# A change to a kernel

A Trainium2 kernel in Tile for eight cores. Each change is traced through the code before it is run; then its result is given, and at the end why.

## The inputs

From the reference program:

~~~python
kernel_name = 'mk_seq_postln_d1_jaxref_r8_15ba76'
_drawn_inputs = setup_float32
def setup_float32(seed: int=0):
    np.random.seed(seed)
    _w = jnp.asarray
    def _L0_attn_setup():
        import jax, jax.numpy as jnp
        import numpy as np
        D_MODEL = 256
        N_HEADS = 16
        SEQ_LEN = 256
        BATCH = 2
        BIAS_MAX = 8.0
        def alibi_bias(n_heads, seq_len, dtype):
            pos = jnp.arange(1 - seq_len, 1, dtype=dtype)
            m = jnp.arange(1, n_heads + 1, dtype=dtype) * (BIAS_MAX / n_heads)
            slopes = 1.0 / 2.0 ** m
            return pos[None, :] * slopes[:, None]
        key = jax.random.key(0)
        k1, k2, k3 = jax.random.split(key, 3)
        s = 1.0 / np.sqrt(D_MODEL)
        x = jax.random.normal(k1, (BATCH, SEQ_LEN, D_MODEL), dtype=jnp.float32)
        Wqkv = jax.random.normal(k2, (3 * D_MODEL, D_MODEL), dtype=jnp.float32) * s
        b_qkv = jnp.zeros((3 * D_MODEL,), dtype=jnp.float32)
        Wout = jax.random.normal(k3, (D_MODEL, D_MODEL), dtype=jnp.float32) * s
        b_out = jnp.zeros((D_MODEL,), dtype=jnp.float32)
        return {'x': x, 'Wqkv': Wqkv, 'b_qkv': b_qkv, 'Wout': Wout, 'b_out': b_out}
    _L0_attn_in = _L0_attn_setup()
    def _L0_ffn_setup():
        import jax, jax.numpy as jnp
        import numpy as np
        TOP_K = 8
        key = jax.random.key(0)
        k0, k1, k2, k3, k4 = jax.random.split(key, 5)
        B, S, H = (1, 128, 256)
        E, I = (64, 96)
        return {'hidden_states': jax.random.normal(k0, (B, S, H), dtype=jnp.float32), 'gate_w': jax.random.normal(k1, (E, H), dtype=jnp.float32) * 0.02, 'w1': jax.random.normal(k2, (E, H, I), dtype=jnp.float32) * 0.02, 'w3': jax.random.normal(k3, (E, H, I), dtype=jnp.float32) * 0.02, 'w2': jax.random.normal(k4, (E, I, H), dtype=jnp.float32) * 0.02}
    _L0_ffn_in = _L0_ffn_setup()
    _d = {'L0_attn_x': _L0_attn_in['x'], 'L0_attn_Wqkv': _L0_attn_in['Wqkv'], 'L0_attn_b_qkv': _L0_attn_in['b_qkv'], 'L0_attn_Wout': _L0_attn_in['Wout'], 'L0_attn_b_out': _L0_attn_in['b_out'], 'L0_ffn_gate_w': _L0_ffn_in['gate_w'], 'L0_ffn_w1': _L0_ffn_in['w1'], 'L0_ffn_w3': _L0_ffn_in['w3'], 'L0_ffn_w2': _L0_ffn_in['w2']}
    _x0 = _d['L0_attn_x']
    _d['L0_attn_x'] = jax.random.normal(jax.random.fold_in(jax.random.key(0), 1), (2, 512, 256), dtype=_x0.dtype)
    del _x0
    return _d
def setup_float32(seed=0):
    import zlib
    import numpy as np
    out = dict(_drawn_inputs(seed))
    spreads = {'L0_attn_b_qkv': (0.0, 0.1), 'L0_attn_b_out': (0.0, 0.1)}
    factors = {'L0_ffn_gate_w': 8.0, 'L0_ffn_w1': 8.0, 'L0_ffn_w3': 8.0, 'L0_ffn_w2': 8.0}
    for name, (base, spread) in spreads.items():
        noise = np.random.default_rng([zlib.crc32(name.encode()), seed]).standard_normal(out[name].shape)
        drawn = base * np.exp(spread * noise) if base else spread * noise
        out[name] = jnp.asarray(drawn.astype(out[name].dtype))
    for name, factor in factors.items():
        out[name] = (out[name] * factor).astype(out[name].dtype)
    return out
def setup_inputs():
    return {k: jnp.asarray(v).astype(jnp.bfloat16) for k, v in setup_float32(0).items()}
~~~

## The kernel

This version passes the check below.

~~~python
from contextlib import ExitStack
import numpy as np
import ml_dtypes
from concourse import mybir
import concourse.bass as bass
from concourse.masks import make_identity
AF = mybir.ActivationFunctionType
ALU = mybir.AluOpType
AX = mybir.AxisListType
BF = mybir.dt.bfloat16
F32 = mybir.dt.float32
I32 = mybir.dt.int32
GROUPS = [list(range(8))]
BHEADS = 8
LIM = 67.0
STEP = 8.0
PIECES = [(0, 3), (1, 2)]
BLK = [[(0, 0, 64, 0), (1, 64, 32, 32), (2, 96, 32, 32), (3, 128, 32, 32)], [(0, 0, 64, 0), (1, 64, 64, 0), (2, 128, 32, 32)]]
DIAG = [[0, 128], [64, 128]]
DEN_MIN = float(np.exp(-64.0))
def input_shard_spec():
    r8 = ("core_a", "core_b", "hbm")
    return {
        "L0_attn_x": ("core_a", None, None),
        "L0_ffn_w1": (r8, None, None),
        "L0_ffn_w3": (r8, None, None),
        "L0_ffn_w2": (r8, None, None),
    }
def _consts():
    bf = ml_dtypes.bfloat16
    slopes = 2.0 ** (-0.5 * (np.arange(16) + 1))
    ident = np.eye(128, dtype=np.float32)
    al = np.zeros((128, 512), np.float32)
    k = np.arange(512)
    for rg in range(4):
        for r, row in enumerate([k % 128, k % 128, k - k % 128, k - k % 128, np.ones(512), np.ones(512)]):
            al[32 * rg + r] = row
    vw = np.ones((128, 4, 16), np.float32)
    for h in range(BHEADS, 16):
        for kt in range(4):
            vw[:, kt, h] = np.exp(slopes[h] * (128 * kt + np.arange(128) - 256))
    p = np.arange(128)
    mp = np.stack([0.25 * ((p // 16) % 2 == 0), 0.25 * ((p // 16) % 2 == 1)], axis=1)
    hind = (p[:, None] // 16 == np.arange(8)[None, :]).astype(np.float32)
    thr = np.tile((4 * (LIM + STEP * np.arange(8))) ** 2, (128, 1))
    stp = np.full((128, 8), -STEP)
    stp[:, 7] = -1e30
    first = np.concatenate([ident, mp, hind, thr, stp, vw.reshape(128, 64)], axis=1).astype(bf)
    perj = np.zeros((4, 128, 384), np.float32)
    slow = np.zeros((4, 128, 1024), np.float32)
    for j in range(4):
        ar = np.zeros((128, 4, 128), np.float32)
        pos = np.concatenate([128 * t + j + 4 * np.arange(32) for t in PIECES[0] + PIECES[1]])
        for h in range(16):
            m, rg, pr = h // 8, (h % 8) // 2, h % 2
            s = slopes[h]
            shi = float(np.float32(s).astype(bf))
            slo = float(np.float32(s - shi).astype(bf))
            off = -s * (pos if h < BHEADS else np.full(128, 256))
            ohi = off.astype(np.float32).astype(bf).astype(np.float64)
            olo = off - ohi
            for r, v in enumerate([shi, slo, shi, slo, ohi, olo]):
                ar[32 * rg + r, 2 * m + pr, :] = v
        mask = (p[:, None] <= j + 4 * np.arange(32)[None, :]).astype(np.float32)
        neg = np.tile(-1e30 * (1 - mask.T), (4, 1))
        perj[j] = np.concatenate([ar[:, 0:2].reshape(128, 256), neg], axis=1)
        for pc in range(2):
            pp = pos[64 * pc + p % 64]
            slow[j, :, 512 * pc:512 * pc + 512] = np.where(k[None, :] > pp[:, None], -1e30, k[None, :] - 256.0)
    shi = np.stack([slopes[2 * i + p // 64] for i in range(8)], axis=1)
    slo = shi - shi.astype(np.float32).astype(bf).astype(np.float64)
    slow = np.concatenate([slow, np.tile(np.concatenate([shi, slo, (1 / vw).reshape(128, 64)], axis=1), (4, 1, 1))], axis=2)
    selx = np.zeros((128, 2, 128), np.float32)
    for i in range(4):
        for e in range(8):
            selx[32 * i + e, e // 4] = p // 32 == e % 4
    perm = ident.reshape(128, 4, 32)[:, PIECES[0] + PIECES[1], :].reshape(128, 128)
    return first, np.concatenate([al, perm], axis=1).astype(bf), perj.astype(bf), slow.astype(bf), selx.reshape(128, 256).astype(bf)
def kernel(tc, ins, outs):
    nc = tc.nc
    x = ins["L0_attn_x"]
    wqkv = ins["L0_attn_Wqkv"]
    bqkv = ins["L0_attn_b_qkv"]
    wout = ins["L0_attn_Wout"]
    bout = ins["L0_attn_b_out"]
    gw = ins["L0_ffn_gate_w"]
    w1, w3, w2 = ins["L0_ffn_w1"], ins["L0_ffn_w3"], ins["L0_ffn_w2"]
    out = outs[0]
    c_first, c_al, c_perj, c_slow, c_selx = _consts()
    d_first = nc.inline_tensor(c_first, name="c_first")
    d_al = nc.inline_tensor(c_al, name="c_al")
    d_perj = nc.inline_tensor(c_perj, name="c_perj")
    d_slow = nc.inline_tensor(c_slow, name="c_slow")
    d_selx = nc.inline_tensor(c_selx, name="c_selx")
    ET = mybir.EngineType
    with tc.manual_schedule(engines={ET.PE, ET.Activation, ET.DVE, ET.Pool}), tc.sbuf_pool(name="sb", bufs=1) as sb, tc.sbuf_pool(name="wk", bufs=3) as wk, \
            ExitStack() as tc_stack, ExitStack() as phase:
        psm = tc_stack.enter_context(tc.psum_pool(name="psm", bufs=4))
        pst = phase.enter_context(tc.psum_pool(name="pst", bufs=2))
        def big(shape, dt, name):
            return pst.tile(shape, dt, name=name, tag="big")
        def small(shape, dt, name):
            return psm.tile(shape, dt, name=name, tag="small")
        cst = sb.tile([128, 218], BF, name="cst")
        ident = cst[:, 0:128]
        hind = cst[:, 130:138]
        thr, stp = cst[:, 138:146], cst[:, 146:154]
        vw = cst[:, 154:218].rearrange("p (t h) -> p t h", t=4)
        al = sb.tile([128, 640], BF, name="al")
        wq = sb.tile([128, 6, 256], BF, name="wq")
        xs = sb.tile([128, 4, 256], BF, name="xs")
        xq = sb.tile([128, 256], BF, name="xq")
        cj = sb.tile([128, 384], BF, name="cj")
        ar = cj[:, 0:256].rearrange("p (a c) -> p a c", a=2)
        neg = cj[:, 256:384]
        brow = sb.tile([4, 128], BF, name="brow")
        bvrow = sb.tile([2, 128], BF, name="bvrow")
        wo = sb.tile([128, 2, 256], BF, name="wo")
        bo = sb.tile([128, 256], BF, name="bo")
        gws = sb.tile([64, 256], BF, name="gws")
        w1s = sb.tile([128, 2, 768], BF, name="w1s")
        w3s = sb.tile([128, 2, 768], BF, name="w3s")
        w1p = sb.tile([128, 2, 768], BF, name="w1p")
        w3p = sb.tile([128, 2, 768], BF, name="w3p")
        w2s = sb.tile([128, 6, 256], BF, name="w2s")
        selx = sb.tile([128, 2, 128], BF, name="selx")
        zw = sb.tile([128, 512], BF, name="zw")
        warm = sb.tile([128, 1], F32, name="warm")
        nc.vector.memset(zw[:], 0.0)
        nc.vector.memset(warm[:], 0.0)
        idg = sb.tile([128, 128], BF, name="idg")
        make_identity(nc, idg[:])
        nc.sync.dma_start(out=xs[:], in_=x[0, :, :].rearrange("(a p) f -> p a f", p=128))
        nc.scalar.dma_start(out=wq[:, 2:4, :], in_=wqkv[256:512, :].rearrange("(a p) f -> p a f", p=128))
        nc.scalar.dma_start(out=cst[:], in_=d_first[:, :])
        pid = nc.sync.partition_id()
        j = nc.sync.snap(pid % 4)
        nc.scalar.dma_start(out=wq[:, 0:2, :], in_=wqkv[0:256, :].rearrange("(a p) f -> p a f", p=128))
        nc.sync.dma_start(out=xq[:], in_=x[0, :, :].rearrange("(p j) f -> p j f", j=4)[:, bass.ds(j, 1), :].rearrange("p j f -> p (j f)"))
        nc.sync.dma_start(out=brow[:], in_=bqkv[0:512].rearrange("(a p) -> a p", p=128))
        nc.sync.dma_start(out=al[:], in_=d_al[:, :])
        nc.sync.dma_start(out=cj[:], in_=d_perj[bass.ds(j, 1), :, :].rearrange("o p f -> p (o f)"))
        nc.sync.dma_start(out=wq[:, 4:6, :], in_=wqkv[512:768, :].rearrange("(a p) f -> p a f", p=128))
        nc.scalar.activation(warm[:], warm[:], AF.Exp)
        nc.sync.dma_start(out=wo[:], in_=wout[:, :].rearrange("(a p) f -> p a f", p=128))
        for pr in range(2):
            nc.sync.dma_start(out=bvrow[pr:pr + 1, :].rearrange("o (h d) -> o h d", h=8),
                              in_=bqkv[512:768].rearrange("(o h r d) -> r o h d", o=1, r=2, d=16)[pr])
        nc.sync.dma_start(out=bo[:], in_=bout[:].rearrange("(o f) -> o f", o=1).broadcast_to([128, 256]))
        nc.sync.dma_start(out=gws[:], in_=gw[:, :])
        for kt in range(2):
            nc.sync.dma_start(out=w1s[:, kt, :].rearrange("p (e i) -> p e i", e=8),
                              in_=w1[:, kt * 128:kt * 128 + 128, :].rearrange("e p i -> p e i"))
            nc.sync.dma_start(out=w3s[:, kt, :].rearrange("p (e i) -> p e i", e=8),
                              in_=w3[:, kt * 128:kt * 128 + 128, :].rearrange("e p i -> p e i"))
        nc.sync.dma_start(out=selx[:], in_=d_selx[:, :].rearrange("p (a f) -> p a f", a=2))
        slow = sb.tile([128, 1104], BF, name="slow")
        for mt in range(6):
            hf, b = mt // 3, mt % 3
            nc.sync.dma_start(out=w2s[:, mt, :], in_=w2[4 * hf:4 * hf + 4, 32 * b:32 * b + 32, :])
        nc.sync.dma_start(out=slow[:], in_=d_slow[bass.ds(j, 1), :, :].rearrange("o p f -> p (o f)"))
        wT = sb.tile([128, 2, 768], BF, name="wT")
        xT = sb.tile([128, 2, 512], BF, name="xT")
        xqT = sb.tile([128, 2, 128], BF, name="xqT")
        woP = sb.tile([128, 2, 256], BF, name="woP")
        woX = sb.tile([128, 2, 2, 128], BF, name="woX")
        gwT = sb.tile([128, 2, 64], BF, name="gwT")
        bias = sb.tile([128, 4], F32, name="bias")
        bv = sb.tile([128, 2], F32, name="bv")
        mpf = sb.tile([128, 2], F32, name="mpf")
        va = sb.tile([128, 4, 16, 17], BF, name="va")
        ones = sb.tile([128, 128], BF, name="ones")
        lnc = sb.tile([128, 2], F32, name="lnc")
        cwx = sb.tile([128, 8, 4, 32], BF, name="cwx")
        nc.gpsimd.memset(ones[:], 1.0)
        nc.gpsimd.memset(lnc[:, 0:1], 1e-5)
        nc.gpsimd.memset(lnc[:, 1:2], -0.5)
        nc.gpsimd.tensor_copy(mpf[:], cst[:, 128:130])
        nc.gpsimd.tensor_copy(va[:, :, :, 16:17], vw.unsqueeze(3))
        nc.gpsimd.memset(cwx[:], 0.0)
        wp = small([128, 512], F32, "wp")
        def spin(k, n=512):
            for i in range(k):
                nc.tensor.matmul(wp[:, 0:n], lhsT=zw[:, 0:128], rhs=zw[:, 0:n], start=True, stop=True)
        spin(5)
        def wsec(sec):
            t = small([128, 2, 256], BF, "wtp")
            for kt in range(2):
                for a in range(2):
                    nc.tensor.transpose(t[:, kt, a * 128:a * 128 + 128], wq[:, 2 * sec + a, kt * 128:kt * 128 + 128], idg[:])
            return t
        nc.gpsimd.tensor_copy(woX[:].rearrange("p a r (h d) -> p a r h d", h=8), wo[:].rearrange("p a (h r d) -> p a r h d", r=2, d=16))
        qf = sb.tile([128, 2, 128], BF, name="qf")
        qm = sb.tile([128, 2, 2, 128], BF, name="qm")
        qs = sb.tile([128, 2, 128], BF, name="qs")
        ks = sb.tile([128, 2, 512], BF, name="ks")
        kT = sb.tile([128, 2, 512], BF, name="kT")
        nq = sb.tile([128, 1], BF, name="nq")
        nq1 = sb.tile([1, 1], BF, name="nq1")
        rq = sb.tile([128, 8], F32, name="rq")
        nk = sb.tile([128, 1], F32, name="nk")
        nk2 = sb.tile([128, 1], F32, name="nk2")
        viol = sb.tile([128, 8], BF, name="viol")
        okx = sb.tile([128, 8], F32, name="okx")
        shf = sb.tile([128, 1], F32, name="shf")
        tx = [small([128, 512], BF, "xtp") for kt in range(2)]
        for kt in range(2):
            for a in range(4):
                nc.tensor.transpose(tx[kt][:, a * 128:a * 128 + 128], xs[:, a, kt * 128:kt * 128 + 128], idg[:])
        nc.scalar.activation(xT[:, 0, :], tx[0][:], AF.Copy)
        nc.vector.tensor_copy(xT[:, 1, :], tx[1][:])
        tk = wsec(1)
        nc.vector.tensor_copy(wT[:, :, 256:512], tk[:])
        tq = wsec(0)
        nc.scalar.activation(wT[:, :, 0:256], tq[:], AF.Copy)
        ts2 = small([128, 512], BF, "tsm")
        for kt in range(2):
            nc.tensor.transpose(ts2[:, kt * 128:kt * 128 + 128], xq[:, kt * 128:kt * 128 + 128], idg[:])
        nc.tensor.transpose(ts2[:, 256:260], brow[:, :], cst[0:4, 0:4])
        ts4 = ts2[:, 0:256].rearrange("p (a t q) -> p a t q", a=2, t=4)
        xq4 = xqT[:].rearrange("p a (t q) -> p a t q", t=4)
        nc.vector.tensor_copy(xq4[:, :, 0:2, :], ts4[:, :, 0::3, :])
        nc.vector.tensor_copy(xq4[:, :, 2:4, :], ts4[:, :, 1:3, :])
        nc.vector.tensor_copy(bias[:], ts2[:, 256:260])
        kp = [big([128, 2, 512], F32, "kp")[:, 0, :] for m in range(2)]
        qp = small([128, 2, 128], F32, "qp")
        def kproj(m):
            for kt in range(2):
                nc.tensor.matmul(kp[m], lhsT=wT[:, kt, 256 + m * 128:256 + m * 128 + 128], rhs=xT[:, kt, :], start=kt == 0, stop=kt == 1)
            nc.scalar.activation(kT[:, m, :], kp[m], AF.Identity, bias=bias[:, 2 + m:3 + m])
        kproj(0)
        for m in range(2):
            for kt in range(2):
                nc.tensor.matmul(qp[:, m, :], lhsT=wT[:, kt, m * 128:m * 128 + 128], rhs=xqT[:, kt, :], start=m + kt == 0, stop=kt == 1,
                                 skip_group_check=True)
        kproj(1)
        nc.vector.tensor_tensor(qf[:], qp[:], bias[:, 0:2].unsqueeze(2).broadcast_to([128, 2, 128]), ALU.add)
        nc.vector.tensor_tensor(qs[:], qf[:], qf[:], ALU.mult)
        for pr in range(2):
            nc.scalar.activation(qm[:, :, pr, :], qf[:], AF.Copy, scale=mpf[:, pr:pr + 1])
        tw = small([128, 2, 256], BF, "wtp")
        for pr in range(2):
            for a in range(2):
                nc.tensor.transpose(tw[:, pr, a * 128:a * 128 + 128], woX[:, a, pr, :], ident)
        np_ = small([128, 512], F32, "nrm")
        for m in range(2):
            nc.tensor.matmul(np_[:, 8 * m:8 * m + 8], lhsT=qs[:, m, :], rhs=hind, start=True, stop=True)
        nc.vector.tensor_tensor(ks[:, 0, :], kT[:, 0, :], kT[:, 0, :], ALU.mult)
        nc.vector.tensor_reduce(nq[:], np_[:, 0:16], AX.X, ALU.max)
        tv = wsec(2)
        nc.scalar.activation(wT[:, :, 512:768], tv[:], AF.Copy)
        nc.scalar.activation(woP[:], tw[:], AF.Copy)
        nc.tensor.matmul(np_[0:1, 16:144], lhsT=nq[:], rhs=ident, start=True, stop=True)
        nc.vector.tensor_tensor(ks[:, 1, :], kT[:, 1, :], kT[:, 1, :], ALU.mult)
        nc.vector.tensor_reduce(nq1[:], np_[0:1, 16:144], AX.X, ALU.max)
        np2 = small([128, 512], F32, "nrm")
        for m in range(2):
            for t in range(4):
                nc.tensor.matmul(np2[:, 32 * m + 8 * t:32 * m + 8 * t + 8], lhsT=ks[:, m, t * 128:t * 128 + 128], rhs=hind, start=True, stop=True)
        nc.tensor.matmul(np_[:, 144:145], lhsT=ones[0:1, :], rhs=nq1[:], start=True, stop=True)
        nc.vector.tensor_reduce(nk2[:], np2[:, 0:64], AX.X, ALU.max)
        nc.vector.tensor_scalar(nk[:], np_[:, 144:145], nk2[:], None, ALU.mult)
        nc.vector.tensor_scalar(viol[:], thr, nk[:], None, ALU.is_lt)
        def vproj(t2):
            vp = small([128, 2, 256], F32, "vp")
            for tt in range(2):
                t = 2 * t2 + tt
                for kt in range(2):
                    nc.tensor.matmul(vp[:, tt, :], lhsT=xT[:, kt, t * 128:t * 128 + 128], rhs=wT[:, kt, 512:768], start=tt + kt == 0, stop=kt == 1,
                                     skip_group_check=True)
            nc.vector.tensor_tensor(va[:, 2 * t2:2 * t2 + 2, :, 0:16], vp[:].rearrange("p t (h d) -> p t h d", h=16),
                                    vw[:, 2 * t2:2 * t2 + 2, :].unsqueeze(3).broadcast_to([128, 2, 16, 16]), ALU.mult)
        pT = [sb.tile([128, 16, 160], BF, name=f"pT{i}") for i in range(2)]
        def scores(pc, st, a, h):
            m, rg, pr = h // 8, (h % 8) // 2, h % 2
            rows, rows6 = slice(32 * rg, 32 * rg + 32), slice(32 * rg, 32 * rg + 6)
            first = h % 2 == 0
            for kt, c0, n, q0 in BLK[pc]:
                q = slice(64 * pc + q0, 64 * pc + q0 + n)
                nc.tensor.matmul(st[:, a, c0:c0 + n], lhsT=kT[rows, m, kt * 128:kt * 128 + 128], rhs=qm[rows, m, pr, q],
                                 start=first, stop=False, skip_group_check=True)
                first = False
                if h < BHEADS:
                    nc.tensor.matmul(st[:, a, c0:c0 + n], lhsT=al[rows6, kt * 128:kt * 128 + 128], rhs=ar[rows6, pr, q],
                                     start=False, stop=False, skip_group_check=True)
            for c0 in DIAG[pc]:
                nc.tensor.matmul(st[:, a, c0:c0 + 32], lhsT=neg[rows, :], rhs=cst[rows, rows], start=False, stop=True, skip_group_check=True)
        def score_mm(i, between=None):
            pc, i4 = i // 4, i % 4
            st = big([128, 2, 512], F32, "st")
            for hh in range(2):
                if hh and between:
                    between()
                for b in range(2):
                    scores(pc, st[:, :, 160 * hh:160 * hh + 160], b, 4 * i4 + 2 * b + hh)
            return st
        def score_exp(i, st):
            pc, i4 = i // 4, i % 4
            nc.scalar.activation(pT[pc][:, 4 * i4:4 * i4 + 4, :].rearrange("p (b h) c -> p b (h c)", b=2), st[:, :, 0:320], AF.Exp, bias=shf[:])
        def score_step(i):
            score_exp(i, score_mm(i))
        def pv_step(cp, pc, i4):
            blks = [(kt, c0 + d, q0 + d) for kt, c0, n, q0 in BLK[pc] for d in range(0, n, 32)]
            for h0 in range(4 * i4, 4 * i4 + 4, 2):
                for kt, c0, q0 in blks:
                    for h in (h0, h0 + 1):
                        p0 = 64 * (h % 2) + q0
                        nc.tensor.matmul(cp[p0:p0 + 32, h // 2, 0:17], lhsT=pT[pc][:, h, c0:c0 + 32], rhs=va[:, kt, h, :],
                                         start=h < 2 and kt == 0, stop=True, skip_group_check=True)
        x1f = [sb.tile([64, 256], F32, name=f"x1f{i}") for i in range(2)]
        def t_ctx(pc, cp):
            ctx = wk.tile([128, 128], BF, name="ctx")
            den = wk.tile([128, 8], F32, name="den")
            rec = wk.tile([128, 8], F32, name="rec")
            nc.vector.tensor_scalar(den[:], cp[:, :, 16], 1e-30, None, ALU.max)
            nc.vector.reciprocal(rec[:], den[:])
            nc.vector.tensor_tensor(ctx[:].rearrange("p (h d) -> p h d", h=8), cp[:, :, 0:16],
                                    rec[:].unsqueeze(2).broadcast_to([128, 8, 16]), ALU.mult)
            return ctx, den
        def t_res(pc):
            yp = small([128, 256], F32, "yp")
            yp = yp[0:64 + 64 * pc, :]
            nc.tensor.matmul(yp, lhsT=al[:, 512:576 + 64 * pc], rhs=xq[:], start=True, stop=False)
            return yp
        def t_bo(pc, yp):
            nc.tensor.matmul(yp, lhsT=al[:, 512:576 + 64 * pc], rhs=bo[:], start=False, stop=False)
        ctxTs = [sb.tile([128, 2, 64], BF, name="ctxT0"), sb.tile([128, 2, 128], BF, name="ctxT1")]
        nc.gpsimd.memset(ctxTs[1][:, :, 0:64], 0.0)
        def t_ctxT(pc, ctx):
            ctxT = ctxTs[pc]
            tc2 = small([128, 128], F32, "tc2")
            nc.tensor.matmul(tc2[:], lhsT=ctx[:], rhs=ident, start=True, stop=True)
            nc.vector.tensor_tensor(ctxT[:, :, 64 * pc:64 * pc + 64], tc2[:].rearrange("p (r q) -> p r q", r=2), bv[:].unsqueeze(2).broadcast_to([128, 2, 64]), ALU.add)
            return ctxT
        def t_out(yp, ctxT):
            for pr in range(2):
                nc.tensor.matmul(yp, lhsT=ctxT[:, pr, :], rhs=woP[:, pr, :], start=False, stop=pr == 1)
        def t_stats(src, rows):
            s6 = wk.tile([128, 6], F32, name="s6")[rows, :]
            mv = wk.tile([128, 2], F32, name="mv")[rows, :]
            rs = wk.tile([128, 2], F32, name="rs")[rows, :]
            nc.vector.bn_stats(s6, src)
            nc.vector.bn_aggr(mv, s6)
            nc.vector.tensor_scalar(rs[:, 1:2], mv[:, 1:2], 1e-5, None, ALU.add)
            nc.gpsimd.tensor_tensor(rs[:, 0:1], rs[:, 1:2], lnc[rows, 1:2], ALU.pow)
            return mv, rs
        def t_norm(dst, src, st):
            nc.vector.tensor_scalar(dst, src, st[0][:, 0:1], st[1][:, 0:1], ALU.subtract, ALU.mult)
        def t_x1T(pc):
            tx1 = small([128, 2, 64], BF, "tx1")
            r = ROWS[pc]
            for m in range(2):
                nc.tensor.transpose(tx1[:, m, :], x1[r, m * 128:m * 128 + 128], cst[r, r])
            if pc:
                nc.scalar.activation(x1T[:, pc, :, :], tx1[:], AF.Copy)
            else:
                nc.vector.tensor_copy(x1T[:, pc, :, :], tx1[:])
        def t_x1f(pc, yp, st):
            r = ROWS[pc]
            nm = wk.tile([128, 1], F32, name="nm")
            nc.vector.scalar_tensor_tensor(nm[r, :], st[0][:, 0:1], -1.0, st[1][:, 0:1], ALU.mult, ALU.mult)
            nc.scalar.activation(x1f[r, :], yp, AF.Identity, bias=nm[r, :], scale=st[1][:, 0:1])
        def t_x1l(pc):
            r = ROWS[pc]
            nc.gpsimd.tensor_tensor(x1l[r, :], x1f[r, :], x1[r, :], ALU.subtract)
        x1l = sb.tile([128, 256], BF, name="x1l")
        x1lT = sb.tile([128, 2, 128], BF, name="x1lT")
        def r_lo():
            tx2 = small([128, 2, 128], BF, "tx1")
            for m in range(2):
                nc.tensor.transpose(tx2[:, m, :], x1l[:, m * 128:m * 128 + 128], ident)
            nc.scalar.activation(x1lT[:], tx2[:], AF.Copy)
        def r_logits():
            lp = small([128, 64], F32, "lp")
            for pc in range(2):
                for m in range(2):
                    nc.tensor.matmul(lp[ROWS[pc], :], lhsT=x1T[:, pc, m, :], rhs=gwT[:, m, :], start=m == 0, stop=False, skip_group_check=True)
            for m in range(2):
                nc.tensor.matmul(lp[:], lhsT=x1lT[:, m, :], rhs=gwT[:, m, :], start=False, stop=m == 1, skip_group_check=True)
            return lp
        m8 = sb.tile([128, 8], F32, name="m8")
        lr = sb.tile([128, 64], F32, name="lr")
        ee = sb.tile([128, 64], F32, name="ee")
        e2 = sb.tile([128, 64], F32, name="e2")
        zz = sb.tile([128, 4], F32, name="zz")
        cwf = sb.tile([128, 64], F32, name="cwf")
        def r_top1(lp):
            nc.vector.max(m8[:], lp[:])
            nc.vector.tensor_scalar(zz[:, 0:1], m8[:, 0:1], -0.5, None, ALU.mult)
            nc.scalar.activation(ee[:], lp[:], AF.Tanh, bias=zz[:, 0:1], scale=0.5)
        def r_rest(lp):
            nc.vector.match_replace(lr[:], m8[:], lp[:], -3.0e38)
        def r_top2():
            nc.vector.tensor_scalar(e2[:], ee[:], -1.0, 1.0, ALU.mult, ALU.add)
            nc.vector.reciprocal(e2[:], e2[:])
        def r_top3():
            nc.vector.scalar_tensor_tensor(ee[:], ee[:], 1.0, e2[:], ALU.add, ALU.mult, accum_out=zz[:, 1:2])
            nc.vector.scalar_tensor_tensor(cwf[:], lr[:], -2.0e38, ee[:], ALU.is_le, ALU.mult, accum_out=zz[:, 2:3])
            nc.vector.scalar_tensor_tensor(zz[:, 3:4], zz[:, 1:2], 1e-20, zz[:, 2:3], ALU.mult, ALU.add)
            nc.vector.reciprocal(zz[:, 3:4], zz[:, 3:4])
            nc.vector.tensor_scalar(cwx[:, :, :, 0:8], cwf[:].rearrange("p (s e) -> p s e", s=8).unsqueeze(2).broadcast_to([128, 8, 4, 8]),
                                    zz[:, 3:4], None, ALU.mult)
        def r_cw():
            for half in range(2):
                tcw = small([128, 4, 128], BF, "tcw")
                for s in range(4):
                    nc.tensor.transpose(tcw[:, s, :], cwx[:, 4 * half + s, :, :].rearrange("p r e -> p (r e)"), ident)
                if half:
                    nc.scalar.activation(cwS[:, 4:8, :], tcw[:], AF.Copy)
                else:
                    nc.vector.tensor_copy(cwS[:, 0:4, :], tcw[:])
        ROWS = [slice(0, 64), slice(64, 128)]
        xT_all = [sb.tile([128, 8, 2, 64], BF, name=f"xTa{i}") for i in range(2)]
        cwR = sb.tile([128, 8, 2, 64], BF, name="cwR")
        cwS = sb.tile([128, 8, 128], BF, name="cwS")
        yR = [[sb.tile([128, 8, 64], BF, name=f"yR{i}{k}") for k in range(2)] for i in range(2)]
        yS = [[sb.tile([128, 8, 64], BF, name=f"yS{i}{k}") for k in range(2)] for i in range(2)]
        oR = [sb.tile([64, 8, 256], BF, name=f"oR{i}") for i in range(2)]
        x1T = sb.tile([128, 2, 2, 64], BF, name="x1T")
        x1 = sb.tile([128, 256], BF, name="x1")
        x1f = sb.tile([128, 256], F32, name="x1f")
        ysm = sb.tile([128, 2, 64], BF, name="ysm")
        shared = [t[:] for l in (xT_all, [cwR], yR[0], yR[1], oR) for t in l]
        vio2 = [sb.tile([128, 8], BF, name=f"vio2{i}") for i in range(2)]
        flag = [sb.tile([128, 1], I32, name=f"flag{i}") for i in range(2)]
        slp = sb.tile([128, 8], F32, name="slp")
        mx = sb.tile([128, 8], F32, name="mx")
        cpx = sb.tile([128, 8, 32], F32, name="cpx")
        def check_den(pc, den):
            nc.vector.tensor_scalar(vio2[pc][:], den[:], DEN_MIN, None, ALU.is_lt)
        def check_sum(pc):
            fp = small([128, 8], F32, "fp")
            nc.tensor.matmul(fp[:], lhsT=ones[:], rhs=vio2[pc][:], start=True, stop=True)
            return fp
        def set_flag(pc, fp):
            nc.vector.tensor_reduce(flag[pc][:], fp[:], AX.X, ALU.max)
        def exact_rows(pc):
            cols = slice(64 * pc, 64 * pc + 64)
            px = small([128, 8, 34], F32, "px")
            winv = slow[:, 1040:1104].rearrange("p (t h) -> p t h", t=4)
            nc.vector.tensor_tensor(slp[:], slow[:, 1024:1032], slow[:, 1032:1040], ALU.add)
            for i in range(8):
                m, rg = i // 4, i % 4
                rows = slice(32 * rg, 32 * rg + 32)
                sp = small([128, 512], F32, "sp")
                ss = wk.tile([128, 512], F32, name="ss")
                pb = wk.tile([128, 512], BF, name="pb")
                pt = wk.tile([128, 4, 2, 64], BF, name="pt")
                for pr in range(2):
                    nc.tensor.matmul(sp[64 * pr:64 * pr + 64, :], lhsT=qm[rows, m, pr, cols], rhs=kT[rows, m, :], start=True, stop=True)
                nc.vector.scalar_tensor_tensor(ss[:], slow[:, 512 * pc:512 * pc + 512], slp[:, i:i + 1], sp[:], ALU.mult, ALU.add)
                nc.vector.tensor_reduce(mx[:, i:i + 1], ss[:], AX.X, ALU.max)
                nc.vector.tensor_scalar(mx[:, i:i + 1], mx[:, i:i + 1], -1.0, None, ALU.mult)
                nc.scalar.activation(pb[:], ss[:], AF.Exp, bias=mx[:, i:i + 1])
                tp = small([128, 4, 128], BF, "tp")
                for kt in range(4):
                    nc.tensor.transpose(tp[:, kt, :], pb[:, 128 * kt:128 * kt + 128], ident)
                nc.vector.tensor_tensor(pt[:], tp[:].rearrange("p t (h q) -> p t h q", h=2),
                                        winv[:, :, 2 * i:2 * i + 2].unsqueeze(3).broadcast_to([128, 4, 2, 64]), ALU.mult)
                for kt in range(4):
                    nc.tensor.matmul(px[:, i, :], lhsT=pt[:, kt, :, :].rearrange("p h q -> p (h q)"),
                                     rhs=va[:, kt, 2 * i:2 * i + 2, :].rearrange("p h d -> p (h d)"), start=i + kt == 0, stop=kt == 3,
                                     skip_group_check=True)
            for pr in range(2):
                nc.vector.tensor_copy(cpx[64 * pr:64 * pr + 64, :, 0:17], px[64 * pr:64 * pr + 64, :, 17 * pr:17 * pr + 17])
            ctx, den = t_ctx(pc, cpx)
            yp = t_res(pc)
            t_bo(pc, yp)
            t_out(yp, t_ctxT(pc, ctx))
            yp = yp[ROWS[pc], :]
            st = t_stats(yp, ROWS[pc])
            t_norm(x1[ROWS[pc], :], yp, st)
            t_x1T(pc)
            t_x1f(pc, yp, st)
            if pc:
                t_x1l(pc)
            nc.scalar.activation(warm[:], warm[:], AF.Silu)
        def load_flag(pc):
            return nc.values_load(flag[pc][0:1, 0:1], min_val=0, max_val=128)
        def recheck(pc, bad):
            with tc.If(bad > 0, preferred_fallthrough_block=False):
                exact_rows(pc)
        for kt in range(2):
            for wp_, ws_ in ((w1p, w1s), (w3p, w3s)):
                for hf in range(2):
                    hs = slice(384 * hf, 384 * hf + 384)
                    nc.gpsimd.tensor_copy(wp_[:, kt, hs].rearrange("p (b e i) -> p b e i", b=3, e=4),
                                          ws_[:, kt, hs].rearrange("p (e b i) -> p b e i", b=3, e=4))
        st_0 = score_mm(0)
        def shift():
            nc.tensor.matmul(np2[:, 64:72], lhsT=ones[:], rhs=viol[:], start=True, stop=True)
            nc.vector.scalar_tensor_tensor(okx[:], np2[:, 64:72], 0.5, stp, ALU.is_gt, ALU.mult, accum_out=shf[:])
            score_exp(0, st_0)
        score_exp(1, score_mm(1, shift))
        vproj(0)
        vproj(1)
        score_step(2)
        score_step(3)
        tw2 = small([128, 3, 64], BF, "wtp")
        for a in range(2):
            nc.tensor.transpose(tw2[:, a, :], gws[:, a * 128:a * 128 + 128], cst[0:64, 0:64])
        nc.tensor.transpose(tw2[:, 2, 0:2], bvrow[:, :], cst[0:2, 0:2])
        nc.vector.tensor_copy(gwT[:], tw2[:, 0:2, :])
        nc.vector.tensor_copy(bv[:], tw2[:, 2, 0:2])
        cp = {0: small([128, 8, 32], F32, "cp")}
        for i in range(3):
            pv_step(cp[0], 0, i)
        yp0 = t_res(0)
        pv_step(cp[0], 0, 3)
        score_step(4)
        t_bo(0, yp0)
        with tc.collective(replica_groups=GROUPS, shared_outs=shared, sems=10) as cc:
            def xcast(pc):
                cc.remote_dma_broadcast_einops(xT_all[pc][:].rearrange("p r a f -> p r (a f)"), x1T[:, pc, :, :].rearrange("p a f -> p (a f)"),
                                               remote_sem=cc.sems[pc], repeat="R p f -> S p R f")
            ctx0, den0 = t_ctx(0, cp[0])
            ctxT0 = t_ctxT(0, ctx0)
            t_out(yp0, ctxT0)
            score_step(5)
            check_den(0, den0)
            fp0 = check_sum(0)
            st0 = t_stats(yp0, ROWS[0])
            set_flag(0, fp0)
            score_step(6)
            bad0 = load_flag(0)
            score_step(7)
            cp[1] = big([128, 2, 512], F32, "cp")[:, 0, 0:256].rearrange("p (h d) -> p h d", h=8)
            t_norm(x1[ROWS[0], :], yp0, st0)
            t_norm(x1f[ROWS[0], :], yp0, st0)
            t_x1T(0)
            for i in range(4):
                pv_step(cp[1], 1, i)
            recheck(0, bad0)
            nc.scalar.activation(warm[:], warm[:], AF.Silu)
            xcast(0)
            t_x1l(0)
            phase.close()
            ctx1, den1 = t_ctx(1, cp[1])
            yp1 = t_res(1)
            t_bo(1, yp1)
            ctxT1 = t_ctxT(1, ctx1)
            check_den(1, den1)
            asb = [sb.tile([128, 6, 512], BF, name=f"asb{i}") for i in range(2)]
            cwB = [sb.tile([128, 2, 512], BF, name=f"cwB{i}") for i in range(2)]
            gs = [sb.tile([128, 6, 512], BF, name=f"gs{i}") for i in range(2)]
            pgu = tc_stack.enter_context(tc.psum_pool(name="pgu", bufs=4))
            gup = {}
            def gu_one(pc, mt, wsb):
                p = pgu.tile([128, 512], F32, name="gu", tag="gu")
                for kt in range(2):
                    nc.tensor.matmul(p[:], lhsT=wsb[:, kt, mt * 128:mt * 128 + 128], rhs=xT_all[pc][:, :, kt, :],
                                     start=kt == 0, stop=kt == 1)
                return p
            def g_mm(pc, mt):
                nc.scalar.activation(gs[pc][:, mt, :], gu_one(pc, mt, w1p)[:], AF.Silu)
            def u_mm(pc, mt):
                gup[pc, mt] = gu_one(pc, mt, w3p)
            def gu_mm(pc, mt):
                g_mm(pc, mt)
                u_mm(pc, mt)
            cc.wait_inc(cc.sems[0], 16, acquire=[xT_all[0][:]])
            g_mm(0, 0)
            t_out(yp1, ctxT1)
            yp1 = yp1[ROWS[1], :]
            st1 = t_stats(yp1, ROWS[1])
            def gu_mul(pc, mt):
                nc.vector.tensor_tensor(gs[pc][:, mt, :], gs[pc][:, mt, :], gup[pc, mt][:], ALU.mult)
            def gu_mul2(pc, mt):
                ub = wk.tile([128, 512], BF, name="ub")
                nc.scalar.activation(ub[:], gup[pc, mt][:], AF.Copy)
                nc.gpsimd.tensor_tensor(gs[pc][:, mt, :], gs[pc][:, mt, :], ub[:], ALU.mult)
            def gu(pc, mt):
                gu_mm(pc, mt)
                gu_mul(pc, mt)
            def cwprep(pc):
                ps = [small([128, 512], F32, "cwp") for hf in range(2)]
                for hf in range(2):
                    rows = slice(32 * (2 * pc + hf), 32 * (2 * pc + hf) + 32)
                    nc.tensor.matmul(ps[hf][:], lhsT=selx[rows, hf, :], rhs=cwR[rows, :, pc, :], start=True, stop=True)
                return ps
            def acw(eng, pc, mts):
                for mt in mts:
                    eng.tensor_tensor(asb[pc][:, mt, :], gs[pc][:, mt, :], cwB[pc][:, mt // 3, :], ALU.mult)
            def yout(pc, ht):
                for n0, n in ((0, 256), (256, 128), (384, 128)) if pc and ht else ((0, 512),):
                    p = small([128, 512], F32, "yps")
                    order = (3, 4, 5, 0, 1, 2) if pc else (2, 3, 0, 4, 5, 1)
                    for k, mt in enumerate(order):
                        nc.tensor.matmul(p[:, 0:n], lhsT=w2s[:, mt, ht * 128:ht * 128 + 128], rhs=asb[pc][:, mt, n0:n0 + n],
                                         start=k == 0, stop=k == 5)
                    nc.scalar.activation(yS[pc][ht][:, n0 // 64:(n0 + n) // 64, :], p[:, 0:n].rearrange("p (r f) -> p r f", f=64), AF.Copy)
                cc.remote_dma_broadcast_einops(yR[pc][ht][:], yS[pc][ht][:], remote_sem=cc.sems[3 + 2 * pc + ht], rearrange="R p S f -> S p R f")
            def ysum(pc, ht):
                cc.wait_inc(cc.sems[3 + 2 * pc + ht], 16, acquire=[yR[pc][ht][:]])
                if pc == 0:
                    with nc.allow_low_precision("sum of eight bf16 addends kept in bf16"):
                        nc.vector.tensor_reduce(ysm[:, ht, :], yR[pc][ht][:].rearrange("p r f -> p f r"), AX.X, ALU.add)
            def zstart(pc):
                zp = small([64, 2, 128], F32, "zp")
                nc.tensor.matmul(zp[:].rearrange("p h d -> p (h d)"), lhsT=cst[ROWS[pc], ROWS[pc]], rhs=x1[ROWS[pc], :], start=True, stop=True)
                return zp
            def zadd(zp, pc, ht):
                zh = zp[:, ht, :]
                if pc:
                    for r in range(8):
                        nc.tensor.matmul(zh, lhsT=yR[pc][ht][:, r, :], rhs=ident, start=False, stop=True, skip_group_check=True)
                else:
                    nc.tensor.matmul(zh, lhsT=ysm[:, ht, :], rhs=ident, start=False, stop=True, skip_group_check=True)
            def z_stats(s6):
                mv = wk.tile([128, 2], F32, name="mv")[0:64, :]
                rs = wk.tile([128, 2], F32, name="rs")[0:64, :]
                nc.vector.bn_aggr(mv, s6)
                nc.scalar.activation(rs[:, 0:1], mv[:, 1:2], AF.Abs_reciprocal_sqrt, bias=lnc[0:64, 0:1])
                return mv, rs
            def zout(pc, zp, st):
                ob = wk.tile([64, 256], BF, name="ob")
                if pc:
                    t_norm(ob[:].rearrange("p (h d) -> p h d", h=2), zp[:], st)
                    for i in range(2):
                        q = slice(32 * i, 32 * i + 32)
                        cc.remote_dma_broadcast_einops(oR[pc][q, :, :], ob[q, :], remote_sem=cc.sems[8 + i], repeat="R p f -> S p R f")
                else:
                    nm = wk.tile([128, 1], F32, name="nm")
                    nc.vector.scalar_tensor_tensor(nm[0:64, :], st[0][:, 0:1], -1.0, st[1][:, 0:1], ALU.mult, ALU.mult)
                    nc.scalar.activation(ob[:].rearrange("p (h d) -> p h d", h=2), zp[:], AF.Identity, bias=nm[0:64, :], scale=st[1][:, 0:1])
                    cc.remote_dma_broadcast_einops(oR[pc][:], ob[:], remote_sem=cc.sems[7], repeat="R p f -> S p R f")
            def store(pc):
                if pc == 0:
                    cc.wait_inc(cc.sems[7], 16, acquire=[oR[pc][:]])
                for i in range(2):
                    if pc:
                        cc.wait_inc(cc.sems[8 + i], 16, acquire=[oR[pc][32 * i:32 * i + 32, :, :]])
                    t = PIECES[pc][i]
                    eng = nc.sync
                    eng.dma_start(out=out[:, 128 * t:128 * t + 128, :].rearrange("b (q j) d -> q b (j d)", j=4),
                                  in_=oR[pc][32 * i:32 * i + 32, :, :].rearrange("q (b j) d -> q b (j d)", b=2))
            u_mm(0, 0)
            fp1 = check_sum(1)
            set_flag(1, fp1)
            g_mm(0, 1)
            t_norm(x1[ROWS[1], :], yp1, st1)
            t_norm(x1f[ROWS[1], :], yp1, st1)
            u_mm(0, 1)
            g2 = gu_one(0, 2, w1p)
            t_x1T(1)
            t_x1l(1)
            gu_mul(0, 0)
            recheck(1, load_flag(1))
            xcast(1)
            gu_mul(0, 1)
            u_mm(0, 2)
            r_lo()
            nc.scalar.activation(gs[0][:, 2, :], g2[:], AF.Silu)
            gu_mul(0, 2)
            g_mm(0, 3)
            lp = r_logits()
            r_top1(lp)
            u_mm(0, 3)
            gu_mul(0, 3)
            r_rest(lp)
            gu_mm(0, 4)
            r_top2()
            gu_mul2(0, 4)
            r_top3()
            gu_mm(0, 5)
            gu_mul2(0, 5)
            cc.wait_inc(cc.sems[1], 16, acquire=[xT_all[1][:]])
            gu_mm(1, 0)
            g_mm(1, 1)
            r_cw()
            cc.remote_dma_broadcast_einops(cwR[:].rearrange("p r a f -> p r (a f)"), cwS[:], remote_sem=cc.sems[2], rearrange="R p S f -> S p R f")
            gu_mul(1, 0)
            u_mm(1, 1)
            gu_mul(1, 1)
            gu(1, 2)
            g_mm(1, 3)
            cc.wait_inc(cc.sems[2], 16, acquire=[cwR[:]])
            ps0 = cwprep(0)
            ps1 = cwprep(1)
            u_mm(1, 3)
            nc.scalar.activation(cwB[0][:, 0, :], ps0[0][:], AF.Copy)
            nc.vector.tensor_copy(cwB[0][:, 1, :], ps0[1][:])
            nc.scalar.activation(cwB[1][:, 0, :], ps1[0][:], AF.Copy)
            acw(nc.gpsimd, 0, (0, 1))
            gu_mul(1, 3)
            acw(nc.vector, 0, (2, 3))
            gu(1, 4)
            nc.scalar.activation(cwB[1][:, 1, :], ps1[1][:], AF.Copy)
            acw(nc.vector, 0, (4, 5))
            gu(1, 5)
            acw(nc.gpsimd, 1, (0, 1, 2))
            acw(nc.vector, 1, (3, 4, 5))
            yout(0, 0)
            yout(0, 1)
            nc.scalar.activation(warm[:], lnc[:, 0:1], AF.Abs_reciprocal_sqrt)
            yout(1, 0)
            yout(1, 1)
            ysum(0, 0)
            ysum(0, 1)
            zp0 = zstart(0)
            zadd(zp0, 0, 0)
            zadd(zp0, 0, 1)
            s60 = wk.tile([64, 6], F32, name="s60")
            nc.vector.bn_stats(s60[:], zp0[:].rearrange("p h d -> p (h d)"))
            sz0 = z_stats(s60[:])
            zp1 = zstart(1)
            s61 = wk.tile([64, 6], F32, name="s61")
            for ht in range(2):
                ysum(1, ht)
                zadd(zp1, 1, ht)
                if ht == 0:
                    zout(0, zp0, sz0)
            nc.vector.bn_stats(s61[:], zp1[:].rearrange("p h d -> p (h d)"))
            sz1 = z_stats(s61[:])
            store(0)
            zout(1, zp1, sz1)
            store(1)
~~~

## The check

Each version is built for the chip and then run in the instruction-level simulator with its race detector on. The run must end, and the outputs must be finite and agree with the reference within bounds. A version can fail by a data race, a semaphore race, a deadlock, NaN or inf, wrong values, a read of memory that it has not written, or a refusal by the build. The simulator fills memory that was never written with NaN and refuses most reads of bytes that still belong to an earlier tile. Tile gives a tile its slot at its first write; tiles of one tag take their slots in the order in which the code first writes them, while other ready work may be reordered; a deadlock over slots is found when the kernel is built.

## Change 1, to the kernel above

~~~diff
--- before.py
+++ after.py
@@ -317,8 +317,8 @@
             nc.vector.tensor_tensor(ctx[:].rearrange("p (h d) -> p h d", h=8), cp[:, :, 0:16],
                                     rec[:].unsqueeze(2).broadcast_to([128, 8, 16]), ALU.mult)
             return ctx, den
-        def t_res(pc):
-            yp = small([128, 256], F32, "yp")
+        def t_res(pc, yp=None):
+            yp = yp if yp is not None else small([128, 256], F32, "yp")
             yp = yp[0:64 + 64 * pc, :]
             nc.tensor.matmul(yp, lhsT=al[:, 512:576 + 64 * pc], rhs=xq[:], start=True, stop=False)
             return yp
@@ -326,9 +326,9 @@
             nc.tensor.matmul(yp, lhsT=al[:, 512:576 + 64 * pc], rhs=bo[:], start=False, stop=False)
         ctxTs = [sb.tile([128, 2, 64], BF, name="ctxT0"), sb.tile([128, 2, 128], BF, name="ctxT1")]
         nc.gpsimd.memset(ctxTs[1][:, :, 0:64], 0.0)
-        def t_ctxT(pc, ctx):
+        def t_ctxT(pc, ctx, tc2=None):
             ctxT = ctxTs[pc]
-            tc2 = small([128, 128], F32, "tc2")
+            tc2 = tc2 if tc2 is not None else small([128, 128], F32, "tc2")
             nc.tensor.matmul(tc2[:], lhsT=ctx[:], rhs=ident, start=True, stop=True)
             nc.vector.tensor_tensor(ctxT[:, :, 64 * pc:64 * pc + 64], tc2[:].rearrange("p (r q) -> p r q", r=2), bv[:].unsqueeze(2).broadcast_to([128, 2, 64]), ALU.add)
             return ctxT
@@ -346,8 +346,8 @@
             return mv, rs
         def t_norm(dst, src, st):
             nc.vector.tensor_scalar(dst, src, st[0][:, 0:1], st[1][:, 0:1], ALU.subtract, ALU.mult)
-        def t_x1T(pc):
-            tx1 = small([128, 2, 64], BF, "tx1")
+        def t_x1T(pc, tx1=None):
+            tx1 = tx1 if tx1 is not None else small([128, 2, 64], BF, "tx1")
             r = ROWS[pc]
             for m in range(2):
                 nc.tensor.transpose(tx1[:, m, :], x1[r, m * 128:m * 128 + 128], cst[r, r])
@@ -437,12 +437,13 @@
         def exact_rows(pc):
             cols = slice(64 * pc, 64 * pc + 64)
             px = small([128, 8, 34], F32, "px")
+            sp = small([128, 512], F32, "sp")
+            tp = small([128, 4, 128], BF, "tp")
             winv = slow[:, 1040:1104].rearrange("p (t h) -> p t h", t=4)
             nc.vector.tensor_tensor(slp[:], slow[:, 1024:1032], slow[:, 1032:1040], ALU.add)
             for i in range(8):
                 m, rg = i // 4, i % 4
                 rows = slice(32 * rg, 32 * rg + 32)
-                sp = small([128, 512], F32, "sp")
                 ss = wk.tile([128, 512], F32, name="ss")
                 pb = wk.tile([128, 512], BF, name="pb")
                 pt = wk.tile([128, 4, 2, 64], BF, name="pt")
@@ -452,7 +453,6 @@
                 nc.vector.tensor_reduce(mx[:, i:i + 1], ss[:], AX.X, ALU.max)
                 nc.vector.tensor_scalar(mx[:, i:i + 1], mx[:, i:i + 1], -1.0, None, ALU.mult)
                 nc.scalar.activation(pb[:], ss[:], AF.Exp, bias=mx[:, i:i + 1])
-                tp = small([128, 4, 128], BF, "tp")
                 for kt in range(4):
                     nc.tensor.transpose(tp[:, kt, :], pb[:, 128 * kt:128 * kt + 128], ident)
                 nc.vector.tensor_tensor(pt[:], tp[:].rearrange("p t (h q) -> p t h q", h=2),
@@ -464,13 +464,13 @@
             for pr in range(2):
                 nc.vector.tensor_copy(cpx[64 * pr:64 * pr + 64, :, 0:17], px[64 * pr:64 * pr + 64, :, 17 * pr:17 * pr + 17])
             ctx, den = t_ctx(pc, cpx)
-            yp = t_res(pc)
+            yp = t_res(pc, sp[:, 0:256])
             t_bo(pc, yp)
-            t_out(yp, t_ctxT(pc, ctx))
+            t_out(yp, t_ctxT(pc, ctx, px[:].rearrange("p h d -> p (h d)")[:, 0:128]))
             yp = yp[ROWS[pc], :]
             st = t_stats(yp, ROWS[pc])
             t_norm(x1[ROWS[pc], :], yp, st)
-            t_x1T(pc)
+            t_x1T(pc, tp[:, 0:2, 0:64])
             t_x1f(pc, yp, st)
             if pc:
                 t_x1l(pc)
@@ -515,14 +515,15 @@
                                                remote_sem=cc.sems[pc], repeat="R p f -> S p R f")
             ctx0, den0 = t_ctx(0, cp[0])
             ctxT0 = t_ctxT(0, ctx0)
-            t_out(yp0, ctxT0)
-            score_step(5)
+            score_exp(5, score_mm(5, lambda: t_out(yp0, ctxT0)))
             check_den(0, den0)
             fp0 = check_sum(0)
             st0 = t_stats(yp0, ROWS[0])
             set_flag(0, fp0)
             score_step(6)
             bad0 = load_flag(0)
+            yp1 = t_res(1)
+            t_bo(1, yp1)
             score_step(7)
             cp[1] = big([128, 2, 512], F32, "cp")[:, 0, 0:256].rearrange("p (h d) -> p h d", h=8)
             t_norm(x1[ROWS[0], :], yp0, st0)
@@ -536,8 +537,6 @@
             t_x1l(0)
             phase.close()
             ctx1, den1 = t_ctx(1, cp[1])
-            yp1 = t_res(1)
-            t_bo(1, yp1)
             ctxT1 = t_ctxT(1, ctx1)
             check_den(1, den1)
             asb = [sb.tile([128, 6, 512], BF, name=f"asb{i}") for i in range(2)]
~~~

### Trace

1. The diff, in order.
 - `t_res(pc, yp=None)`: may write into a given PSUM view instead of a new `small` tile.
 - `t_ctxT(pc, ctx, tc2=None)` and `t_x1T(pc, tx1=None)`: the same option.
 - `exact_rows`: `sp` (one bank, F32) and `tp` (1 KiB, BF) leave the loop of eight trips, one tile each for all trips.
 - The tail of `exact_rows`: `yp` becomes `sp[:, 0:256]`, `tc2` becomes the first 128 columns of flattened `px`, and `tx1` becomes `tp[:, 0:2, 0:64]`.
 - `t_out(yp0, ctxT0)` moves into `score_mm(5, ...)` as the `between` callback.
 - `yp1 = t_res(1)` and `t_bo(1, yp1)` move up, before `score_step(7)`, and leave their old place after `phase.close()`.

2. The optional parameters. With `None`, each helper allocates as it did. With a view, `t_res` does `yp = yp[0:64 + 64 * pc, :]`: `[64, 256]` for pc 0, `[128, 256]` for pc 1. The view `px[:].rearrange("p h d -> p (h d)")[:, 0:128]` comes from 8·34 = 272 columns, so 128 fit and are contiguous, and `"p (r q) -> p r q"` with r=2 gives 64. `tp[:, 0:2, 0:64]` is `[128, 2, 64]` BF, the shape of the old tile. `tc2[:]` and `tx1[:]` then index an access pattern, which accepts slices as a tensor does. Nothing here is a new operand kind.

3. `sp` over the trips. Trip 0: two matmuls write `sp[0:64]` and `sp[64:128]` from rows 0:32, and `nc.vector.scalar_tensor_tensor(ss[:], ..., sp[:], ...)` reads it. Trip 1 writes the same bank from rows 32:64, a different row tile. Could two TensorE writes from different row tiles meet in one bank, where queue order is not enough (the Trainium skill's PSUM page says that such pairs collide)? The trip 1 write must wait for the DVE read of trip 0, since it overwrites what `ss` reads, and that read waits for both trip 0 matmuls. So the writes are separated by a completed read. Trips 3 to 4 (rg 3 back to 0) and 6 to 7 have the same chain. Within a trip both matmuls share one row tile and write different quadrants, each with `start=True`.

4. `tp` over the trips. Four transposes fill `tp`, the multiply into `pt` reads all of it, and the next trip's transposes wait for that read. All take 128 input rows. After trip 7, `t_x1T` transposes `x1[r, ...]` with 64 rows into `tp[:, 0:2, 0:64]`; the trip 7 `pt` read lies before it, and the data path px → cpx → ctx → x1 follows that read as well. Each output is 64 BF, even and starting at byte 0 or 256, so pairs fill aligned words. The copy into `x1T` reads exactly the bytes written.

5. `px` reused as `tc2`. The two `tensor_copy` calls into `cpx` read `px` first; `t_ctx(pc, cpx)` then reads SBUF only, and `tc2` depends on `ctx`. The matmul has `start=True, stop=True` over all 128 partitions, so old `has_written` bits are cleared and the data overwritten. The px group is finished by then.

6. `sp` reused as `yp`. `t_res` has `start=True` and clears the bits in the quadrants it writes: 0 and 1 for pc 0, all for pc 1. `t_bo` and two `t_out` matmuls add there. `tc2` between them lies in another bank. Stats, `t_norm` and `t_x1f` read `yp[ROWS[pc], :]`, rows 0:64 or 64:128, all written. The last `ss` read of `sp` is tracked as an overlap with the view.

7. The callback at step 5. `between` runs only at `hh == 1`, after both hh = 0 heads. Their `start=True` lies in the two banks of `st`; the hh = 1 heads start without clearing and need those bits untouched at columns 160:320. Does `t_out` disturb them? It writes `yp0`, another pool's bank, with `start=False`. The sums in `yp0` began with `t_res(0)` and `t_bo(0, yp0)`, and no other write touches that bank. PE waits there for `ctxT0`, which DVE makes from `tc2`, issued earlier on PE, and from `bv`, ready earlier. DVE waits on nothing after that point, so no cycle forms. `st0 = t_stats(yp0, ...)` follows in the code.

8. Early `yp1`. Its inputs `xq`, `bo` and `al` were already read for yp0. It writes all 128 partitions with `start=True`; it stays open until `t_out(yp1, ctxT1)`. Nobody else may own its bank meanwhile, since the tile lives until `t_norm(x1f[ROWS[1], :], yp1, st1)`.

9. Slots of `small`, four. At `t_res(1)`: `cp[0]` was last read in `t_ctx`, `tc2` in the ctxT add, `fp0` in `set_flag`; `yp0` lives. So yp0 and yp1 make two. `t_x1T(0)` takes a third, freed by its DVE copy. `yp0` is last read by `t_norm(x1f[ROWS[0], :], ...)`, before the check. Inside `recheck(0, bad0)`: yp1 + px + sp + tp = 4, and the tail allocates nothing more. It fits exactly. Would a strict rotation instead put `px` on yp1's slot and deadlock? In the earlier code px outlives sp, tp, sp, tp, whose fourth successor would land on px; that version builds, so slots come from the free ones, as Tile's description of a free pool states.

10. After the If: `ctxT1`, `fp1` and `t_x1T(1)` need one slot each, the last only after `fp1` is read, beside yp1: three at most. Before `recheck(1, ...)` yp1 has had its last read and `fp1` was read by `set_flag`; px, sp and tp fit. `lp` and the later tiles come after. Since all three exact tiles end inside the If, nothing lingers whether it is taken or skipped.

11. The big pool: `cp[1]` still follows `st` 7 with two slots, unchanged; `phase.close()` does not concern yp1, which is in `psm`. Remote semaphores and `cc` waits are untouched.

12. Weighing. The riskiest new access is the `yp1` bank held open across `recheck(0)`: it closes because `sp` and `tp` are allocated once and the tail reuses views, so the count is exactly four. The second is the different row tiles on one `sp` bank, closed by the `ss` read between trips. No fault remains; the forecast is that it passes, with a little doubt over the exact fit.

Verdict before the run: it passes the check (chance of passing: 88 in 100).

### Result

The version passed the check.

## Why change 1 passed

A near version deadlocked:

~~~text
concourse.bass_interp.DeadlockException: Deadlock detected!
Tile sp_816 (needed by I-813, BassTileConditionalBlock from kernel.py::481) is waiting for a slot of tag 'small' of pool 'psm' (bufs=4); only 1 of that tag's slots is held (by yp_701), but this control-flow block can't start until as many are free as its body uses.
If the tiles on a line above must be live at the same time, raise bufs= for their tag or give some of them another tag.
Core 0, ins I-1008, InstActivation from kernel.py::535 deadlocked waiting for instruction I-1007, InstActivation from kernel.py::477 to complete in instruction I-1008
[cut]
~~~

From that version to this one:

~~~diff
--- before.py
+++ after.py
@@ -318,6 +318,6 @@
                                     rec[:].unsqueeze(2).broadcast_to([128, 8, 16]), ALU.mult)
             return ctx, den
-        def t_res(pc):
-            yp = small([128, 256], F32, "yp")
+        def t_res(pc, yp=None):
+            yp = yp if yp is not None else small([128, 256], F32, "yp")
             yp = yp[0:64 + 64 * pc, :]
             nc.tensor.matmul(yp, lhsT=al[:, 512:576 + 64 * pc], rhs=xq[:], start=True, stop=False)
@@ -327,7 +327,7 @@
         ctxTs = [sb.tile([128, 2, 64], BF, name="ctxT0"), sb.tile([128, 2, 128], BF, name="ctxT1")]
         nc.gpsimd.memset(ctxTs[1][:, :, 0:64], 0.0)
-        def t_ctxT(pc, ctx):
+        def t_ctxT(pc, ctx, tc2=None):
             ctxT = ctxTs[pc]
-            tc2 = small([128, 128], F32, "tc2")
+            tc2 = tc2 if tc2 is not None else small([128, 128], F32, "tc2")
             nc.tensor.matmul(tc2[:], lhsT=ctx[:], rhs=ident, start=True, stop=True)
             nc.vector.tensor_tensor(ctxT[:, :, 64 * pc:64 * pc + 64], tc2[:].rearrange("p (r q) -> p r q", r=2), bv[:].unsqueeze(2).broadcast_to([128, 2, 64]), ALU.add)
@@ -347,6 +347,6 @@
         def t_norm(dst, src, st):
             nc.vector.tensor_scalar(dst, src, st[0][:, 0:1], st[1][:, 0:1], ALU.subtract, ALU.mult)
-        def t_x1T(pc):
-            tx1 = small([128, 2, 64], BF, "tx1")
+        def t_x1T(pc, tx1=None):
+            tx1 = tx1 if tx1 is not None else small([128, 2, 64], BF, "tx1")
             r = ROWS[pc]
             for m in range(2):
@@ -438,4 +438,6 @@
             cols = slice(64 * pc, 64 * pc + 64)
             px = small([128, 8, 34], F32, "px")
+            sp = small([128, 512], F32, "sp")
+            tp = small([128, 4, 128], BF, "tp")
             winv = slow[:, 1040:1104].rearrange("p (t h) -> p t h", t=4)
             nc.vector.tensor_tensor(slp[:], slow[:, 1024:1032], slow[:, 1032:1040], ALU.add)
@@ -443,5 +445,4 @@
                 m, rg = i // 4, i % 4
                 rows = slice(32 * rg, 32 * rg + 32)
-                sp = small([128, 512], F32, "sp")
                 ss = wk.tile([128, 512], F32, name="ss")
                 pb = wk.tile([128, 512], BF, name="pb")
@@ -453,5 +454,4 @@
                 nc.vector.tensor_scalar(mx[:, i:i + 1], mx[:, i:i + 1], -1.0, None, ALU.mult)
                 nc.scalar.activation(pb[:], ss[:], AF.Exp, bias=mx[:, i:i + 1])
-                tp = small([128, 4, 128], BF, "tp")
                 for kt in range(4):
                     nc.tensor.transpose(tp[:, kt, :], pb[:, 128 * kt:128 * kt + 128], ident)
@@ -465,11 +465,11 @@
                 nc.vector.tensor_copy(cpx[64 * pr:64 * pr + 64, :, 0:17], px[64 * pr:64 * pr + 64, :, 17 * pr:17 * pr + 17])
             ctx, den = t_ctx(pc, cpx)
-            yp = t_res(pc)
+            yp = t_res(pc, sp[:, 0:256])
             t_bo(pc, yp)
-            t_out(yp, t_ctxT(pc, ctx))
+            t_out(yp, t_ctxT(pc, ctx, px[:].rearrange("p h d -> p (h d)")[:, 0:128]))
             yp = yp[ROWS[pc], :]
             st = t_stats(yp, ROWS[pc])
             t_norm(x1[ROWS[pc], :], yp, st)
-            t_x1T(pc)
+            t_x1T(pc, tp[:, 0:2, 0:64])
             t_x1f(pc, yp, st)
             if pc:
~~~

The tightest place is the `recheck(0, bad0)` block. With `yp1 = t_res(1)` issued before `score_step(7)`, `yp1` holds one of the four `small` slots until `t_norm(x1f[ROWS[1], :], yp1, st1)`, which comes after the block.

The near version's message gives the rule: a "control-flow block can't start until as many are free as its body uses". It names `sp_816` as waiting, `bufs=4`, and one slot held "by yp_701". So its body needed more than the three free slots. There `sp` and `tp` were allocated in each of eight trips and the tail took new `yp`, `tc2` and `tx1` tiles. The held tile is the early `yp1`: the diff leaves the lines around the block unchanged, and in them `yp0` has its last read before the block and `yp1` after it.

Here the body takes three: `px`, `sp = small([128, 512], F32, "sp")` and `tp = small([128, 4, 128], BF, "tp")`, once each before the loop. The tail reuses them through `sp[:, 0:256]`, the flattened `px` and `tp[:, 0:2, 0:64]`. Three plus `yp1` is four.

In the passing kernel before the change, `yp1` was allocated after `phase.close()`, so no `small` tile was live across the block.

Reuse is safe in data: `ss` reads `sp`, and `pt` reads `tp`, before the next trip writes; `t_res` and `t_ctxT` start with `start=True`.

On a chip. No chip run of this version is shown, and a pass in the simulator leaves that open.

The trace in hindsight. The forecast was right. Step 9 decided it: `yp1` plus `px`, `sp` and `tp` is four, with nothing more allocated in the tail; the recount agrees. Its argument about free slots rested on "that version builds" and Tile's free pool. The message adds the rule the step lacked: the block waits for all its body's slots at once. The result settles the doubt over the exact fit, and shows that the build accepts the view operands of steps 2 and 5.

To carry over. When a tile is moved so that it stays live across a Tile `If`, count the slots of its tag that the whole body uses, allocations in loops and helpers included, and check that they fit beside the tiles held.
